# A change to a kernel

A Trainium2 kernel in raw Bass for eight cores. Each change is traced through the code before it is run; then its result is given, and at the end why.

## The inputs

From the reference program:

~~~python
kernel_name = 'mk_sandwich_d1_jaxref_1024_4a10fc'
def setup_inputs(seed: int = 0):
    np.random.seed(seed)
    _w = jnp.asarray
    def _L0_attn_setup():
        import jax, jax.numpy as jnp
        import numpy as np
        B, S, HID = (4, 1024, 1024)
        H, D = (16, 64)
        NEG_INF = -10000000000.0
        def rope_alternate(inputs, position, min_timescale=1.0, max_timescale=10000.0):
            d = inputs.shape[-1]
            half = d // 2
            fraction = 2.0 * jnp.arange(half, dtype=jnp.float32) / d
            timescale = min_timescale * (max_timescale / min_timescale) ** fraction
            sinusoid = position[:, :, None, None] / timescale
            sin, cos = (jnp.sin(sinusoid), jnp.cos(sinusoid))
            first, second = jnp.split(inputs, 2, axis=-1)
            return jnp.concatenate([(first * cos - second * sin).astype(inputs.dtype), (second * cos + first * sin).astype(inputs.dtype)], axis=-1)
        key = jax.random.key(seed)
        k1, k2, k3 = jax.random.split(key, 3)
        x = jax.random.normal(k1, (B, S, HID), dtype=jnp.float32)
        wqkv = jax.random.normal(k2, (HID, 3 * H * D), dtype=jnp.float32) * (1.0 / np.sqrt(HID))
        wo = jax.random.normal(k3, (H * D, HID), dtype=jnp.float32) * (1.0 / np.sqrt(H * D))
        return {'x': x, 'wqkv': wqkv, 'wo': wo}
    _L0_attn_in = _L0_attn_setup()
    def _L0_ffn_setup():
        import jax, jax.numpy as jnp
        import numpy as np
        HIDDEN = 1024
        INNER = 4096
        def _weight_quant(w):
            scale = 1.0 / jnp.clip(jnp.mean(jnp.abs(w)), 1e-05)
            wq = jnp.clip(jnp.round(w * scale), -1.0, 1.0) / scale
            return w + jax.lax.stop_gradient(wq - w)
        def _act_quant(x):
            scale = 127.0 / jnp.clip(jnp.max(jnp.abs(x), axis=-1, keepdims=True), 1e-05)
            xq = jnp.clip(jnp.round(x * scale), -128.0, 127.0) / scale
            return x + jax.lax.stop_gradient(xq - x)
        def _bitlinear(x, w):
            return jnp.einsum('bsi,oi->bso', _act_quant(x), _weight_quant(w))
        key = jax.random.key(seed)
        k0, k1, k2, k3 = jax.random.split(key, 4)
        x = jax.random.normal(k0, (4, 2048, HIDDEN), dtype=jnp.float32)
        w_gate = jax.random.normal(k1, (INNER, HIDDEN), dtype=jnp.float32) / np.sqrt(HIDDEN)
        w_up = jax.random.normal(k2, (INNER, HIDDEN), dtype=jnp.float32) / np.sqrt(HIDDEN)
        w_down = jax.random.normal(k3, (HIDDEN, INNER), dtype=jnp.float32) / np.sqrt(INNER)
        return {'x': x, 'w_gate': w_gate, 'w_up': w_up, 'w_down': w_down}
    _L0_ffn_in = _L0_ffn_setup()
    _d = {
        "L0_attn_x": _L0_attn_in["x"],
        "L0_attn_wqkv": _L0_attn_in["wqkv"],
        "L0_attn_wo": _L0_attn_in["wo"],
        "L0_ffn_w_gate": _L0_ffn_in["w_gate"],
        "L0_ffn_w_up": _L0_ffn_in["w_up"],
        "L0_ffn_w_down": _L0_ffn_in["w_down"],
    }
    _x0 = _d["L0_attn_x"]
    _d["L0_attn_x"] = jax.random.normal(jax.random.fold_in(jax.random.key(seed), 1), (4, 4096, 1024), dtype=_x0.dtype)
    del _x0
    return _d
~~~

## The kernel

This version passes the check below. Parts that the changes do not touch are left out, as marked.

~~~python
import numpy as np
import ml_dtypes
from contextlib import ExitStack
import concourse.bass as bass
import concourse.mybir as mybir
from concourse.bass_utils import run_bass_kernel_spmd
F32 = mybir.dt.float32
BF16 = mybir.dt.bfloat16
FP8 = mybir.dt.float8e4
AF = mybir.ActivationFunctionType
ALU = mybir.AluOpType
AX = mybir.AxisListType.X
B, S, DM, H, DH, INNER = 4, 4096, 1024, 16, 64, 4096
NT = 2048
NKB = S // 128
EPS = 1e-5
MAGIC = 12582912.0
PI = 3.14159274
C1 = 6.28125
C2 = 0.0019353071795864769
# ... lines 21 to 26 stand in the diff
    M_ORDER += chunks[:3] + ([(s_ - 1, None)] if s_ else []) + chunks[3:]
M_ORDER += [(3, None)]
NM = len(M_ORDER)
NG = 40
def rows_at(h, s_):
    return NM * h + M_ORDER.index((s_, None)) + 1
def group(n):
# ... lines 34 to 49 stand in the diff
    x_h = nc.dram_tensor("xp", [S, DM], F32, kind="ExternalInput")
    wk_h = nc.dram_tensor("wk", [DM, DM], F32, kind="ExternalInput")
    wq_h = nc.dram_tensor("wq", [DM, DM], F32, kind="ExternalInput")
    wv_h = nc.dram_tensor("wv", [DM, DM], F32, kind="ExternalInput")
    wo_h = nc.dram_tensor("wo", [DM, DM], F32, kind="ExternalInput")
    wg_h = nc.dram_tensor("wgt", [DM, INNER], F32, kind="ExternalInput")
    wu_h = nc.dram_tensor("wut", [DM, INNER], F32, kind="ExternalInput")
    wd_h = nc.dram_tensor("wdt", [INNER, DM], F32, kind="ExternalInput")
    mask_h = nc.dram_tensor("masks", [128, 512], BF16, kind="ExternalInput")
    pos_h = nc.dram_tensor("pos", [128, 1024], F32, kind="ExternalInput")
    frac_h = nc.dram_tensor("frac", [128, 1], F32, kind="ExternalInput")
    idn_h = nc.dram_tensor("ident", [128, 128], BF16, kind="ExternalInput")
    zero_h = nc.dram_tensor("zeros", [2, NT], BF16, kind="ExternalInput")
    out_h = nc.dram_tensor("out", [NT, DM], F32, kind="ExternalOutput")
# ... lines 64 to 74 stand in the diff
    acc = esP.enter_context(nc.psum_tensor("acc", [128, 512], F32))
    mp = [esP.enter_context(nc.psum_tensor("mp%d" % i, [128, 512], F32))
          for i in range(3)]
    esP.close()
    esP = ExitStack()
    esP.enter_context(nc.psum_tensor("sp_acc", [128, 2560], F32))
    mt = [esP.enter_context(nc.psum_tensor("mt%d" % i, [128, 1024], BF16))
          for i in range(3)]
    esP.close()
    lp = es.enter_context(nc.psum_tensor("lp", [128, 2048], F32))
    cp = es.enter_context(nc.psum_tensor("cp", [128, 1024], F32))
    dp = es.enter_context(nc.psum_tensor("dp", [128, 1024], F32))
    def sbuf(stack, name, shape, dt):
# ... lines 88 to 96 stand in the diff
    cc = sbuf(es, "cc", [128, 2], F32)
    esW = ExitStack()
    wt = sbuf(esW, "wt", [128, 2 * 2048], F32)
    esW.close()
    woS = sbuf(es, "woS", [128, 8 * 1024], BF16)
    esA = ExitStack()
    wkS = sbuf(esA, "wkS", [128, 8 * 1024], BF16)
    wqS = sbuf(esA, "wqS", [128, 8 * 1024], BF16)
    wvS = sbuf(esA, "wvS", [128, 8 * 1024], BF16)
    xin = sbuf(esA, "xin", [128, 4 * 1024], F32)
    xn = sbuf(esA, "xn", [128, 4 * 1024], BF16)
    xnT = sbuf(esA, "xnT", [128, 2 * 4096], BF16)
# ... lines 109 to 126 left out
    wgS = sbuf(es, "wgS", [128, 8 * 4096], FP8)
    wuS = sbuf(es, "wuS", [128, 8 * 4096], FP8)
    wdS = sbuf(es, "wdS", [128, 32 * 1024], FP8)
    w8S = [wgS, wuS, wdS]
# ... lines 131 to 141 stand in the diff
    nm = sbuf(esB, "nm", [128, 4], F32)
    tri = sbuf(esB, "tri", [128, 4 * 66], BF16)
    esB.close()
# ... lines 145 to 169 left out
    esC.close()
    def sem(name):
# ... lines 172 to 183 stand in the diff
    d_wt = [sem("d_wt0"), sem("d_wt1")]
    d_wu = [sem("d_wu0"), sem("d_wu1")]
# ... lines 186 to 191 stand in the diff
    d_wo = sem("d_wo")
    d_ct = [sem("d_ct0"), sem("d_ct1")]
# ... lines 194 to 197 left out
    g_cst = sem("g_cst")
# ... lines 199 to 202 left out
    g_kb = sem("g_kb")
    g_w8 = sem("g_w8")
    g_cn = sem("g_cn")
    g_r1 = sem("g_r1")
    g_r2 = sem("g_r2")
    g_r3 = sem("g_r3")
# ... lines 209 to 214 stand in the diff
    s_silu = sem("s_silu")
    s_qt = sem("s_qt")
    v_mv = sem("v_mv")
    v_xn = sem("v_xn")
    v_kr = sem("v_kr")
    v_qr = sem("v_qr")
    v_rot = sem("v_rot")
    v_wsum = sem("v_wsum")
    v_wsc = sem("v_wsc")
    v_m = sem("v_m")
    v_hl = sem("v_hl")
    v_rl = sem("v_rl")
# ... lines 227 to 236 left out
    v_dr = sem("v_dr")
    v_out = sem("v_out")
# ... lines 239 to 245 stand in the diff
    t_o = sem("t_o")
    t_g = sem("t_g")
    t_u = sem("t_u")
    t_dn = sem("t_dn")
    def weight_src(n):
        wi, r = divmod(n, 16)
        if wi < 2:
            src = w_in[wi].ap()[(r // 2) * 128:(r // 2 + 1) * 128,
                                (r % 2) * 2048:(r % 2 + 1) * 2048]
        else:
            src = w_in[2].ap()[r * 256:(r + 1) * 256, :].rearrange(
                "(a p) f -> p a f", p=128)
        return src, wi, r * 2048
    def wt_half(n):
        if n < 32:
            return wt[:, (n % 2) * 2048:(n % 2 + 1) * 2048]
# ... lines 262 to 282 stand in the diff
            e.wait_ge(v_rot, n + 1)
            if r < 4:
                dst = bass.AP(kt_h, g * 256 * S + c * 512,
                              [[S, 128], [128 * S, 2], [1, 512]])
                src = bass.AP(kst, p * 1024, [[4096, 128], [512, 2], [1, 512]])
            else:
                dst = bass.AP(qt_h, g * 256 * NT + c * 256,
                              [[NT, 128], [128 * NT, 2], [1, 256]])
                src = bass.AP(kst, p * 1024, [[4096, 128], [512, 2], [1, 256]])
            e.dma_start(dst, src).then_inc(d_ks[p], 16)
        for t in range(4):
# ... lines 294 to 309 stand in the diff
            e.wait_ge(d_ks[p], 16 * 2 * NCH)
# ... lines 311 to 317 stand in the diff
            if h >= 3:
                e.wait_ge(t_pv, NG * (h - 2))
            for half in range(2):
                r0 = (2 * g + half) * 128 + j * 32
                e.dma_start(kT[b][half * 32:half * 32 + 32, :],
                            kt_h.ap()[r0:r0 + 32, :]).then_inc(d_k[b], 16)
                e.dma_start(qT[b][half * 32:half * 32 + 32, :],
                            qt_h.ap()[r0:r0 + 32, :]).then_inc(d_k[b], 16)
            e.dma_start(qT[b][64:66, :], zero_h.ap()).then_inc(d_k[b], 16)
        def load_v(p):
# ... lines 328 to 346 stand in the diff
            e.dma_start(rb[:], bass.AP(rl_h, h * NT, [[0, 64], [1, NT]])
                        ).then_inc(d_rb, 16)
        def store_ctx(h):
            e.wait_ge(g_cn, h + 1)
# ... lines 351 to 370 stand in the diff
                load_v(h // 2 + 2)
        spread(H - 1)
        store_ctx(H - 1)
        e.wait_ge(d_ctx, 16 * H)
# ... lines 375 to 385 left out
        for i in range(-1, 18):
# ... lines 387 to 404 left out
            if 0 <= i < 16:
                if i >= 2:
                    e.wait_ge(t_dn, i - 1)
                for qh in range(4):
                    e.wait_ge(v_hq, 4 * i + qh + 1)
                    e.dma_start_transpose(
                        bass.AP(hqT, (i % 2) * 4096 + qh * 1024,
                                [[8192, 128], [128, 8], [1, 128]]),
                        hq[:, qh * 1024:(qh + 1) * 1024]).then_inc(d_hqT, 16)
        e.wait_ge(d_out[0], 16 * 8)
        e.wait_ge(d_out[1], 16 * 8)
# ... lines 416 to 422 stand in the diff
            e.dma_start(bass.AP(w_s, 0, [[8192, 128], [1024, 8], [1, 1024]]),
                        w.ap().rearrange("(a p) f -> p a f", p=128)
                        ).then_inc(done, 16)
        load_wx(wk_h, wkS, d_wk)
        def rstd(n, mv, o, rs, done):
            e.tensor_scalar(rs[:, o + 1:o + 2], mv[:, o + 1:o + 2], EPS, None,
                            ALU.add).then_inc(g_ve, 1)
            e.wait_ge(g_ve, n + 1)
            e.tensor_tensor(rs[:, o:o + 1], rs[:, o + 1:o + 2], cc[:, 0:1],
                            ALU.pow).then_inc(done, 1)
# ... lines 433 to 439 left out
        for i in range(2):
            a = ang[:, i * 1024:(i + 1) * 1024]
            e.tensor_scalar(a, pos[:], inv[:, 0:1], i * PI / 2, ALU.mult,
                            ALU.add).then_inc(g_an, 1)
            e.wait_ge(g_an, 6 * i + 1)
            e.tensor_scalar(trn[:], a, 0.15915494309189535, MAGIC, ALU.mult,
                            ALU.add).then_inc(g_an, 1)
            e.wait_ge(g_an, 6 * i + 2)
            e.tensor_scalar(tq[:], trn[:], -MAGIC, -C1, ALU.add,
                            ALU.mult).then_inc(g_an, 1)
            e.wait_ge(g_an, 6 * i + 3)
            e.tensor_tensor(a, a, tq[:], ALU.add).then_inc(g_an, 1)
            e.wait_ge(g_an, 6 * i + 4)
            e.tensor_scalar(tq[:], trn[:], -MAGIC, -C2, ALU.add,
                            ALU.mult).then_inc(g_an, 1)
            e.wait_ge(g_an, 6 * i + 5)
            e.tensor_tensor(a, a, tq[:], ALU.add).then_inc(g_an, 1)
# ... lines 457 to 462 left out
        e.wait_ge(t_v, NKB)
        e.wait_ge(s_ve, NKB)
        e.wait_ge(v_rot, 8 * NCH)
        for p in range(4):
# ... lines 467 to 475 stand in the diff
        def load_w(n):
            src = weight_src(n)[0]
# ... lines 478 to 493 stand in the diff
        def divide(h):
# ... lines 495 to 502 stand in the diff
        for h in range(H):
# ... lines 504 to 509 stand in the diff
                    wo_h.ap().rearrange("(p r) f -> r p f", r=128)
                    ).then_inc(d_wo, 16)
        divide(H - 1)
        e.wait_ge(d_ctx, 16 * H)
        for i in range(-1, 18):
# ... lines 515 to 521 left out
            if 0 <= k < 16:
# ... lines 523 to 526 left out
                e.drain()
                e.tensor_tensor(rs3[:, 2:3], rs3[:, 1:2], cc[:, 0:1],
                                ALU.pow)
                e.drain()
                e.tensor_tensor(rs3[:, 0:1], rs3[:, 2:3], sdv[:, o:o + 1],
                                ALU.mult).then_inc(g_r3, 1)
    def program_scalar(e):
        def load_w(n):
            if n >= 2:
                e.wait_ge(s_ws, n - 1)
            e.dma_start(wt_half(n), weight_src(n)[0]).then_inc(d_wt[n % 2], 16)
        def weight_sum(n):
            e.wait_ge(d_wt[n % 2], 16 * (n // 2 + 1))
# ... lines 540 to 547 stand in the diff
            e.dma_start(val_h.ap()[:, t * 1040:(t + 1) * 1040],
                        vst[:, p * 1040:(p + 1) * 1040]).then_inc(d_vs[p], 16)
        def values(t):
            p, j = t % 2, t % 4
            e.wait_ge(t_v, t + 1)
            if t >= 2:
# ... lines 554 to 564 stand in the diff
                         ang[:, i * 1024:(i + 1) * 1024],
# ... lines 566 to 575 left out
        e.wait_ge(g_cst, 1)
# ... lines 577 to 588 stand in the diff
            if h >= 2:
                e.wait_ge(g_cn, h - 1)
            e.activation(st[h % 2][0:65, s_ * 512:(s_ + 1) * 512],
# ... lines 592 to 597 stand in the diff
            e.wait_ge(t_qk, n + 1)
            if n >= 3:
                e.wait_ge(t_pv, n - 2)
            e.activation(
                bass.AP(pt, (n % 3) * 1024 + o,
                        [[3072, 128], [512, 2], [1, 512 - o]]),
                bass.AP(sp, (n % 2) * 1024 + o,
                        [[2048, 128], [512, 2], [1, 512 - o]]),
# ... lines 606 to 611 stand in the diff
            for c in range(8):
# ... lines 613 to 625 left out
    def program_vector(e):
        def stats(t):
# ... lines 628 to 635 left out
            e.drain()
# ... lines 637 to 661 stand in the diff
                e.wait_ge(t_q, 4 * c + j + 1)
# ... lines 663 to 672 stand in the diff
            e.tensor_tensor(a, fs, cs, ALU.mult)
            e.tensor_tensor(b, sf, sn, ALU.mult).then_inc(read, 1)
            if n >= 4:
                e.wait_ge(d_ks[p], 16 * (n // 4))
            e.drain()
# ... lines 678 to 682 left out
            e.drain().then_inc(v_rot, 1)
# ... lines 684 to 686 left out
        for c in range(NCH):
            for r in range(8):
                if c + 1 < NCH and r % 2 == 0:
                    stats(4 * (c + 1) + r // 2)
                if c == 0 and r == 0:
                    e.wait_ge(d_tab, 16 * 32)
# ... lines 693 to 717 stand in the diff
            e.wait_ge(t_m, n + 1)
            if c is None:
                e.tensor_copy(qT[h % 3][64:66, i * 512:(i + 1) * 512],
                              mt[n % 3][64:66, 0:512]).then_inc(v_m, 1)
            else:
                j, s_ = i % 4, i // 4
                w = 512 if i % 2 or c < i // 2 else 256
                if i % 4 == 0 and c == 0:
                    e.drain()
                e.reduce_max(mc[:, j * 8 + c:j * 8 + c + 1],
                             mp[n % 3][:, 0:w], axis=AX).then_inc(v_m, 1)
                if j == 3 and c == i // 2:
                    e.drain()
                    for a in range(2):
                        e.reduce_max(
# ... lines 733 to 735 left out
                            axis=AX, negate=True)
                    e.drain()
                    e.tensor_copy(bass.AP(tri, 64, [[264, 128], [66, 4]]),
                                  nm[:])
                    e.drain()
                    e.tensor_tensor(bass.AP(tri, 65, [[264, 128], [66, 4]]),
# ... lines 742 to 748 stand in the diff
        e.wait_ge(d_ctx, 16 * H)
        def stats_of(src, o, bs, mv, done):
            e.bn_stats(bs[:, 0:6], src[:, o:o + 512])
            e.bn_stats(bs[:, 6:12], src[:, o + 512:o + 1024])
            e.drain()
            e.bn_aggr(mv[:], bs[:]).then_inc(done, 1)
# ... lines 755 to 757 left out
        def front2(j):
# ... lines 759 to 761 left out
            e.tensor_scalar(x1, cp[:], mv1[:, 0:1], rs1[:, 0:1],
                            ALU.subtract, ALU.mult).then_inc(v_or, 1)
            e.wait_ge(d_xr[j % 2], 16 * (j // 2 + 1))
            e.drain()
            e.tensor_add(x1, x1, xr[:, (j % 2) * 1024:(j % 2 + 1) * 1024]
                         ).then_inc(v_x1, 1)
            e.drain()
            stats_of(x1b, o, bs2, mv2, v_mv2)
        def front3(j):
# ... lines 771 to 775 left out
            e.drain()
            e.reduce_max(qs[:, 0:1], zb[:], axis=AX,
                         apply_absolute_value=True)
            e.drain()
            e.tensor_scalar(qs[:, 1:2], qs[:, 0:1], 1e-5, None, ALU.max)
            e.drain()
# ... lines 782 to 784 left out
            e.drain().then_inc(v_sgu, 1)
            e.tensor_scalar(qs[:, 3:4], qs[:, 2:3], 127.0, None, ALU.mult)
            e.drain()
# ... lines 788 to 791 left out
            e.drain()
# ... lines 793 to 797 left out
        def last2(k):
# ... lines 799 to 803 left out
            e.tensor_scalar(ob, dp[:], mv3[:, 0:1], rs3[:, 0:1],
                            ALU.subtract, ALU.mult).then_inc(v_dr, 1)
            e.drain()
            e.tensor_add(ob, ob, x1b[:, (k % 4) * 1024:(k % 4 + 1) * 1024]
                         ).then_inc(v_out, 1)
        def h_chunk(i, c):
# ... lines 810 to 813 left out
            e.scalar_tensor_tensor(
# ... lines 815 to 817 left out
                ALU.mult, ALU.mult).then_inc(v_h, 1)
        def h_max(half):
            e.drain()
# ... lines 821 to 823 left out
        def h_quant(i):
            o = (i % 4) * 2
            e.drain()
            e.tensor_max(hs[:, 2:3], hs[:, 0:1], hs[:, 1:2])
            e.drain()
            e.tensor_scalar(hs[:, 3:4], hs[:, 2:3], 1e-5, None, ALU.max)
            e.drain()
# ... lines 831 to 833 left out
            e.drain()
            e.tensor_scalar(hs[:, 5:6], hs[:, 4:5], 127.0, None,
                            ALU.mult).then_inc(v_hsc, 1)
# ... lines 837 to 840 left out
            for qh in range(4):
                e.wait_ge(s_qt, 4 * i + qh + 1)
                e.tensor_scalar(hq[:, qh * 1024:(qh + 1) * 1024],
                                hbuf[:, qh * 1024:(qh + 1) * 1024],
                                MAGIC, None, ALU.subtract).then_inc(v_hq, 1)
            e.drain()
# ... lines 847 to 871 left out
        for k in (14, 15):
            last1(k)
# ... lines 874 to 930 stand in the diff
            i, c = M_ORDER[r]
            k, q = kT[h % 3], qT[h % 3]
            if n >= 3:
                e.wait_ge(v_m, n - 2)
            if c is None:
                e.wait_ge(v_hl, 4 * h + i + 1)
                for j in range(4):
                    x = e.transpose(mt[n % 3][0:66, j * 128:(j + 1) * 128],
                                    tri[:, j * 66:(j + 1) * 66], idn[:])
                x.then_inc(t_m, 1)
                return
            if r == 0:
# ... lines 943 to 950 stand in the diff
                             start=False, stop=True)
            x.then_inc(t_m, 1)
        def scores(n):
            h, s_, m = group(n)
            k, q = kT[h % 3], qT[h % 3]
            j = max(0, m - 4 * s_)
            if m == 0:
                e.wait_ge(v_m, rows_at(h, s_))
            if n >= 2:
                e.wait_ge(s_exp, n - 1)
            for a in range(2):
# ... lines 962 to 969 stand in the diff
                                 msk[:, a * 128:(a + 1) * 128], start=False,
                                 stop=True)
            x.then_inc(t_qk, 1)
        def context(n):
            h, s_, m = group(n)
            o = max(0, m - 4 * s_) * 128
            if m == 0 and h % 2 == 0 and s_ == 0:
                e.wait_ge(d_v[h // 2 % 2], 16 * (h // 4 + 1))
            if m == 0 and n > 0:
                e.wait_ge(s_ev, 4 * h + s_)
            e.wait_ge(s_exp, n + 1)
            for a in range(2):
# ... lines 982 to 988 stand in the diff
            x.then_inc(t_pv, 1)
# ... lines 990 to 992 left out
        for n in range(NG * H):
            if n + 1 < NG * H:
# ... lines 995 to 1004 left out
        e.wait_ge(s_ev, 4 * H)
# ... lines 1006 to 1017 left out
        def gate_up(ti):
            e.wait_ge(d_xqT, 16 * (ti + 1))
            for c in range(8):
# ... lines 1021 to 1023 left out
                for w, o, done in ((wgS, 0, t_g), (wuS, 1024, t_u)):
# ... lines 1025 to 1031 left out
                    i.then_inc(done, 1)
# ... lines 1033 to 1046 left out
        e.wait_ge(g_w8, NWT)
# ... lines 1048 to 1120 left out
~~~

## The check

Each version is built for the chip and then run in the instruction-level simulator with its race detector on. The run must end, and the outputs must be finite and agree with the reference within bounds. A version can fail by a data race, a semaphore race, a deadlock, NaN or inf, wrong values, a read of memory that it has not written, or a refusal by the build. The simulator fills memory that was never written with NaN and refuses most reads of bytes that still belong to an earlier tile.

## Change 1, to the kernel above

~~~diff
--- before.py
+++ after.py
@@ -21,6 +21,8 @@
 MASKED = -8e10
 NCH = 8
 NWT = 48
+NWA = 24
+NWB = 4 * (NWT - NWA)
 M_ORDER = []
 for s_ in range(4):
     chunks = [(4 * s_ + j, c) for j in range(4) for c in range((4 * s_ + j) // 2 + 1)]
@@ -34,16 +36,21 @@
     h, r = divmod(n, NG)
     s_ = 0 if r < 4 else 1 if r < 12 else 2 if r < 24 else 3
     return h, s_, r - 2 * s_ * (s_ + 1)
+COST = [0.0]
+for r_ in range(NG):
+    s_, m_ = group(r_)[1:]
+    COST.append(COST[-1] + (4.0 if m_ < 4 * s_ else 4.5 - (m_ - 4 * s_)))
 def maxima_at(n):
     h, r = divmod(n, NG)
     if h == 0 and r < 24:
         s_ = group(n)[1]
         a, b, r0, k = rows_at(0, s_), rows_at(0, s_ + 1), 2 * s_ * (s_ + 1), 4 * s_ + 4
-        return a + (b - a) * (r - r0) // k
-    if h == 0:
-        a = rows_at(0, 3)
-        return a + (2 * NM - a) * (r - 24) // 16
-    return min(NM * (h + 1) + NM * r // NG, NM * H)
+    elif h == 0:
+        a, b, r0, k = rows_at(0, 3), 2 * NM, 24, 16
+    else:
+        a, b, r0, k = NM * (h + 1), NM * (h + 2), 0, NG
+    done = (COST[r] - COST[r0]) / (COST[r0 + k] - COST[r0])
+    return min(a + int((b - a) * done), NM * H)
 def build_nc():
     nc = bass.Bass("TRN2", target_bir_lowering=False)
     es = ExitStack()
@@ -64,11 +71,15 @@
     kt_h = nc.dram_tensor("kt", [8 * 128, S], BF16, kind="Internal")
     qt_h = nc.dram_tensor("qt", [8 * 128, NT], BF16, kind="Internal")
     val_h = nc.dram_tensor("v", [128, NKB * 1040], BF16, kind="Internal")
+    ls_h = nc.dram_tensor("ls", [H, NT], F32, kind="Internal")
     rl_h = nc.dram_tensor("rl", [H, NT], F32, kind="Internal")
+    ws_h = nc.dram_tensor("ws", [128, 3], F32, kind="Internal")
     ctx_h = nc.dram_tensor("ctx", [128, 8 * NT], BF16, kind="Internal")
     w_in = [wg_h, wu_h, wd_h]
     esP = ExitStack()
-    pj = esP.enter_context(nc.psum_tensor("pj", [128, 4096], F32))
+    pj = esP.enter_context(nc.psum_tensor("pj", [128, 3072], F32))
+    tp = [esP.enter_context(nc.psum_tensor("tp%d" % i, [128, 1024], BF16))
+          for i in range(2)]
     esP.close()
     esP = ExitStack()
     sp = esP.enter_context(nc.psum_tensor("sp", [128, 2048], F32))
@@ -88,9 +99,10 @@
         return stack.enter_context(nc.sbuf_tensor(name, shape, dt))
     idn = sbuf(es, "idn", [128, 128], BF16)
     msk = sbuf(es, "msk", [128, 512], BF16)
-    onesf = sbuf(es, "onesf", [128, 128], F32)
-    wsum = sbuf(es, "wsum", [128, NWT], F32)
-    wst3 = sbuf(es, "wst3", [128, 4], F32)
+    wsum = sbuf(es, "wsum", [128, NWA + NWB], F32)
+    wpt = sbuf(es, "wpt", [128, 4], F32)
+    wal = sbuf(es, "wal", [128, 3 * 128], F32)
+    wtot = sbuf(es, "wtot", [128, 4], F32)
     wsc = sbuf(es, "wsc", [128, 4], F32)
     wm = sbuf(es, "wm", [128, 4], F32)
     wm127 = sbuf(es, "wm127", [128, 4], F32)
@@ -131,11 +143,12 @@
     esB = ExitStack()
     kT = [sbuf(esB, "kT%d" % i, [128, S], BF16) for i in range(3)]
     qT = [sbuf(esB, "qT%d" % i, [128, NT], BF16) for i in range(3)]
-    vP = [sbuf(esB, "vP%d" % i, [128, NKB * 130], BF16) for i in range(2)]
+    vP = [sbuf(esB, "vP%d" % i, [128, NKB * 130 + 64], BF16) for i in range(2)]
     pt = sbuf(esB, "pt", [128, 3 * 1024], BF16)
     st = [sbuf(esB, "st%d" % i, [128, NT], F32) for i in range(2)]
-    lg = sbuf(esB, "lg", [128, 512], F32)
-    rg = sbuf(esB, "rg", [128, 512], F32)
+    lg = sbuf(esB, "lg", [128, 2 * 16], F32)
+    rg = sbuf(esB, "rg", [128, 2 * 16], F32)
+    wb = sbuf(esB, "wb", [128, 2 * 512], F32)
     rb = sbuf(esB, "rb", [64, NT], F32)
     cn = sbuf(esB, "cn", [64, NT], BF16)
     mc = sbuf(esB, "mc", [128, 32], F32)
@@ -172,12 +185,12 @@
         return es.enter_context(nc.semaphore(name))
     d_frac = sem("d_frac")
     d_pos = sem("d_pos")
-    d_cst = sem("d_cst")
+    d_idn = sem("d_idn")
+    d_msk = sem("d_msk")
     d_wk = sem("d_wk")
     d_wq = sem("d_wq")
     d_wv = sem("d_wv")
     d_x = [sem("d_x%d" % i) for i in range(4)]
-    d_xt = [sem("d_xt0"), sem("d_xt1")]
     d_tab = sem("d_tab")
     d_ks = [sem("d_ks%d" % i) for i in range(4)]
     d_vs = [sem("d_vs0"), sem("d_vs1")]
@@ -186,6 +199,10 @@
     d_k = [sem("d_k%d" % i) for i in range(3)]
     d_v = [sem("d_v0"), sem("d_v1")]
     d_l = [sem("d_l0"), sem("d_l1")]
+    d_lg = [sem("d_lg0"), sem("d_lg1")]
+    d_wb = [sem("d_wb0"), sem("d_wb1")]
+    d_wp = sem("d_wp")
+    d_wa = sem("d_wa")
     d_rl = sem("d_rl")
     d_rb = sem("d_rb")
     d_ctx = sem("d_ctx")
@@ -209,6 +226,8 @@
     s_inv = sem("s_inv")
     s_tab = sem("s_tab")
     s_ws = sem("s_ws")
+    s_wb = sem("s_wb")
+    s_xt = sem("s_xt")
     s_ve = sem("s_ve")
     s_exp = sem("s_exp")
     s_ev = sem("s_ev")
@@ -239,7 +258,7 @@
     t_k = sem("t_k")
     t_q = sem("t_q")
     t_v = sem("t_v")
-    t_ws = sem("t_ws")
+    t_tp = sem("t_tp")
     t_m = sem("t_m")
     t_qk = sem("t_qk")
     t_pv = sem("t_pv")
@@ -262,21 +281,13 @@
         return bass.AP(wt, (n % 2) * 2048, [[4096, 128], [1024, 2], [1, 1024]])
     def program_sync(e):
         e.dma_start(frac[:], frac_h.ap()).then_inc(d_frac, 16)
+        e.dma_start(idn[:], idn_h.ap()).then_inc(d_idn, 16)
         def load_x(t):
             if t >= 4:
                 e.wait_ge(v_xn, t - 3)
             e.dma_start(xin[:, (t % 4) * 1024:(t % 4 + 1) * 1024],
                         x_h.ap()[t * 128:(t + 1) * 128, :]
                         ).then_inc(d_x[t % 4], 16)
-        def turn(t):
-            c, j = divmod(t, 4)
-            e.wait_ge(v_xn, t + 1)
-            if c >= 2:
-                e.wait_ge(t_v, 4 * (c - 1))
-            e.dma_start_transpose(
-                bass.AP(xnT, (c % 2) * 4096 + j * 128,
-                        [[8192, 128], [512, 8], [1, 128]]),
-                xn[:, j * 1024:(j + 1) * 1024]).then_inc(d_xt[c % 2], 16)
         def store_rot(n):
             c, r = divmod(n, 8)
             g, p = r % 4, n % 4
@@ -294,16 +305,13 @@
             load_x(t)
         e.dma_start(pos[:], pos_h.ap()).then_inc(d_pos, 16)
         for t in range(4):
-            turn(t)
             load_x(t + 4)
-        e.dma_start(idn[:], idn_h.ap()).then_inc(d_cst, 16)
-        e.dma_start(msk[:], mask_h.ap()).then_inc(d_cst, 16)
+        e.dma_start(msk[:], mask_h.ap()).then_inc(d_msk, 16)
         for c in range(NCH):
             for r in range(8):
                 store_rot(8 * c + r)
                 if r % 2 == 0 and c + 1 < NCH:
                     t = 4 * (c + 1) + r // 2
-                    turn(t)
                     if t + 4 < NKB:
                         load_x(t + 4)
         for p in range(4):
@@ -311,7 +319,7 @@
         e.wait_ge(d_vs[0], 16 * 2 * NCH)
         e.wait_ge(d_vs[1], 16 * 2 * NCH)
         e.wait_ge(t_v, NKB)
-        e.wait_ge(s_ws, NWT)
+        e.wait_ge(s_ws, NWA)
         def load_kq(h):
             g, j = divmod(h, 4)
             b = h % 3
@@ -328,19 +336,34 @@
             if p >= 2:
                 e.wait_ge(t_pv, 2 * NG * (p - 1))
             e.dma_start(
-                bass.AP(vP[p % 2], 0, [[NKB * 130, 128], [130, NKB], [1, 130]]),
+                bass.AP(vP[p % 2], 0, [[NKB * 130 + 64, 128], [130, NKB], [1, 130]]),
                 bass.AP(val_h, p * 130, [[NKB * 1040, 128], [1040, NKB], [1, 130]])
             ).then_inc(d_v[p % 2], 16)
         def sums(h, s_):
             e.wait_ge(s_ev, 4 * h + s_ + 1)
-            e.dma_start(lg[32 * (h % 2) + s_:32 * (h % 2) + s_ + 1, :],
+            e.dma_start(ls_h.ap()[h:h + 1, s_ * 512:(s_ + 1) * 512],
                         st[h % 2][64:65, s_ * 512:(s_ + 1) * 512]
                         ).then_inc(d_l[h % 2], 16)
+        def load_sums(h):
+            p = h % 2
+            e.wait_ge(d_l[p], 64 * (h // 2 + 1))
+            if h >= 2:
+                e.wait_ge(v_rl, h - 1)
+            e.dma_start(lg[:, p * 16:(p + 1) * 16],
+                        bass.AP(ls_h, h * NT, [[16, 128], [1, 16]])
+                        ).then_inc(d_lg[p], 16)
+        def scale_sums(n):
+            e.wait_ge(v_wsum, n + 1)
+            e.dma_start(ws_h.ap(), wpt[:, 0:3]
+                        ).then_inc(d_wp, 16)
+            e.wait_ge(d_wp, 16 * (n + 1))
+            e.dma_start(wal[:], bass.AP(ws_h, 0, [[0, 128], [1, 384]])
+                        ).then_inc(d_wa, 16)
         def spread(h):
             e.wait_ge(v_rl, h + 1)
-            r0 = 32 * (h % 2)
-            e.dma_start(bass.AP(rl_h, h * NT, [[512, 4], [1, 512]]),
-                        rg[r0:r0 + 4, :]).then_inc(d_rl, 16)
+            e.dma_start(bass.AP(rl_h, h * NT, [[16, 128], [1, 16]]),
+                        rg[:, (h % 2) * 16:(h % 2) * 16 + 16]
+                        ).then_inc(d_rl, 16)
             e.wait_ge(d_rl, 16 * (h + 1))
             if h > 0:
                 e.wait_ge(g_cn, h)
@@ -351,20 +374,25 @@
             e.dma_start(ctx_h.ap()[(h % 2) * 64:(h % 2) * 64 + 64,
                                    (h // 2) * NT:(h // 2 + 1) * NT],
                         cn[:]).then_inc(d_ctx, 16)
+        e.wait_ge(g_kb, 1)
         load_kq(0)
         load_kq(1)
         load_v(0)
+        scale_sums(0)
         load_kq(2)
         load_v(1)
         for h in range(H):
             sums(h, 0)
             if h > 0:
                 spread(h - 1)
+            if h == 5:
+                scale_sums(1)
             sums(h, 1)
             if h > 0:
                 store_ctx(h - 1)
             sums(h, 2)
             sums(h, 3)
+            load_sums(h)
             if h + 3 < H:
                 load_kq(h + 3)
             if h % 2 == 1 and h // 2 + 2 < 8:
@@ -416,7 +444,6 @@
     def program_gpsimd(e):
         e.memset(cc[:, 0:1], -0.5)
         e.memset(cc[:, 1:2], MAGIC)
-        e.memset(onesf[:], 1.0)
         e.memset(bass.AP(vst, 64, [[2080, 128], [65, 32], [1, 1]]), 1.0)
         e.drain().then_inc(g_cst, 1)
         def load_wx(w, w_s, done):
@@ -467,9 +494,14 @@
             e.wait_ge(d_ks[p], 16 * 2 * NCH)
         e.wait_ge(d_vs[0], 16 * 2 * NCH)
         e.wait_ge(d_vs[1], 16 * 2 * NCH)
-        e.wait_ge(s_ws, NWT)
+        e.wait_ge(s_ws, NWA)
         for b in range(3):
-            e.memset(kT[b][64:66, :], 1.0)
+            e.memset(kT[b][64:128, :], 1.0)
+            e.drain()
+            e.memset(qT[b][64:128, :], 0.0)
+            e.drain()
+        for b in range(2):
+            e.memset(vP[b][:, NKB * 130:NKB * 130 + 64], 0.0)
             e.drain()
         e.memset(tri[:], 0.0)
         e.drain().then_inc(g_kb, 1)
@@ -478,16 +510,24 @@
             e.dma_start(wt_half(n), src).then_inc(d_wu[n % 2], 16)
         def ternary(n):
             src, wi, o = weight_src(n)
-            w = wt[:, (n % 2) * 2048:(n % 2 + 1) * 2048]
             e.wait_ge(d_wu[n % 2], 16 * (n // 2 + 1))
-            e.tensor_scalar(w, w, wsc[:, wi:wi + 1], MAGIC, ALU.mult, ALU.add)
-            e.drain()
-            e.tensor_scalar(w, w, MAGIC + 1.0, MAGIC - 1.0, ALU.min, ALU.max)
-            e.drain()
-            e.tensor_scalar(w, w, -MAGIC, 1.0, ALU.add, ALU.mult)
-            e.drain()
-            e.tensor_copy(w8S[wi][:, o:o + 2048], w,
-                          saturate=False).then_inc(g_w8, 1)
+            w = [wt[:, i:i + 512] for i in range((n % 2) * 2048,
+                                                 (n % 2) * 2048 + 2048, 512)]
+            for i in range(4):
+                e.tensor_scalar(w[i], w[i], wsc[:, wi:wi + 1], MAGIC,
+                                ALU.mult, ALU.add)
+            e.drain()
+            for i in range(4):
+                e.tensor_scalar(w[i], w[i], MAGIC + 1.0, MAGIC - 1.0, ALU.min,
+                                ALU.max)
+            e.drain()
+            for i in range(4):
+                e.tensor_scalar(w[i], w[i], -MAGIC, 1.0, ALU.add, ALU.mult)
+            e.drain()
+            for i in range(4):
+                x = e.tensor_copy(w8S[wi][:, o + i * 512:o + (i + 1) * 512],
+                                  w[i], saturate=False)
+            x.then_inc(g_w8, 1)
             e.drain()
             if n + 2 < NWT:
                 load_w(n + 2)
@@ -495,8 +535,11 @@
             e.wait_ge(d_rb, 16 * (h + 1))
             if h > 0:
                 e.wait_ge(d_ctx, 16 * h)
-            e.tensor_tensor(cn[:], st[h % 2][0:64, :], rb[:],
-                            ALU.mult).then_inc(g_cn, 1)
+            for i in range(0, NT, 512):
+                x = e.tensor_tensor(cn[:, i:i + 512], st[h % 2][0:64, i:i + 512],
+                                    rb[:, i:i + 512], ALU.mult)
+            x.then_inc(g_cn, 1)
+            e.drain()
         e.wait_ge(v_wsc, 1)
         load_w(0)
         load_w(1)
@@ -504,6 +547,8 @@
             ternary(3 * h)
             if h > 0:
                 divide(h - 1)
+            if h == 5:
+                e.wait_ge(v_wsc, 2)
             ternary(3 * h + 1)
             ternary(3 * h + 2)
         e.dma_start(bass.AP(woS, 0, [[8192, 128], [1024, 8], [1, 1024]]),
@@ -540,8 +585,18 @@
             e.drain()
             e.activation(wab[:], wt[:, (n % 2) * 2048:(n % 2 + 1) * 2048],
                          AF.Abs, accum_out=wsum[:, n:n + 1]).then_inc(s_ws, 1)
-            if n + 2 < NWT:
+            if n + 2 < NWA:
                 load_w(n + 2)
+        def turned(t):
+            c, j = divmod(t, 4)
+            e.wait_ge(t_tp, t + 1)
+            if c >= 2:
+                e.wait_ge(t_v, 4 * (c - 1))
+            e.activation(
+                bass.AP(xnT, (c % 2) * 4096 + j * 128,
+                        [[8192, 128], [512, 8], [1, 128]]),
+                bass.AP(tp[t % 2], 0, [[1024, 128], [128, 8], [1, 128]]),
+                AF.Copy).then_inc(s_xt, 1)
         def store_v(t):
             p = t % 2
             e.wait_ge(s_ve, t + 1)
@@ -554,11 +609,14 @@
                 e.wait_ge(d_vs[p], 16 * (t // 2))
             e.activation(
                 bass.AP(vst, p * 1040, [[2080, 128], [65, 16], [1, 64]]),
-                bass.AP(pj, j * 1024, [[4096, 128], [64, 16], [1, 64]]),
+                bass.AP(pj, (2 + j) % 3 * 1024,
+                        [[3072, 128], [64, 16], [1, 64]]),
                 AF.Copy).then_inc(s_ve, 1)
         e.wait_ge(d_frac, 16)
         e.activation(inv[:], frac[:], AF.Exp,
                      scale=-9.210340371976184).then_inc(s_inv, 1)
+        for t in range(4):
+            turned(t)
         for i in range(2):
             e.wait_ge(g_red, i + 1)
             e.activation(tab[:, i * 1024:(i + 1) * 1024],
@@ -577,12 +635,16 @@
         load_w(0)
         load_w(1)
         for c in range(NCH):
-            for n in range(6 * c, 6 * c + 6):
-                weight_sum(n)
+            for j in range(3):
+                weight_sum(3 * c + j)
+                if c + 1 < NCH:
+                    turned(4 * c + 4 + j)
             for t in range(4 * c, 4 * c + 4):
                 values(t)
                 if t > 0:
                     store_v(t - 1)
+                if t == 4 * c and c + 1 < NCH:
+                    turned(4 * c + 7)
         store_v(NKB - 1)
         def evacuate(h, s_):
             e.wait_ge(t_pv, NG * h + 2 * (s_ + 1) * (s_ + 2))
@@ -592,6 +654,24 @@
                          acc[0:65, :], AF.Copy).then_inc(s_ev, 1)
         e.wait_ge(d_vs[0], 16 * 2 * NCH)
         e.wait_ge(d_vs[1], 16 * 2 * NCH)
+        def load_wb(x):
+            n, q = NWA + x // 4, x % 4
+            src = weight_src(n)[0]
+            src = src[:, q * 512:(q + 1) * 512] if n < 32 else \
+                src[:, q // 2, q % 2 * 512:q % 2 * 512 + 512]
+            e.dma_start(wb[:, x % 2 * 512:x % 2 * 512 + 512], src
+                        ).then_inc(d_wb[x % 2], 16)
+        def piece_sum(x):
+            if x > 0:
+                e.wait_ge(s_wb, x)
+            if x + 1 < NWB:
+                load_wb(x + 1)
+            e.wait_ge(d_wb[x % 2], 16 * (x // 2 + 1))
+            w = wb[:, x % 2 * 512:x % 2 * 512 + 512]
+            e.activation(w, w, AF.Abs, accum_out=wsum[:, NWA + x:NWA + x + 1]
+                         ).then_inc(s_wb, 1)
+        e.wait_ge(g_kb, 1)
+        load_wb(0)
         for n in range(NG * H):
             h, s_, m = group(n)
             o = max(0, m - 4 * s_) * 128
@@ -606,6 +686,8 @@
                 AF.Exp, scale=0.125).then_inc(s_exp, 1)
             if m == 0 and n > 0:
                 evacuate(h if s_ else h - 1, (s_ - 1) % 4)
+            if n % 2 == 1 and n // 2 < NWB:
+                piece_sum(n // 2)
         evacuate(H - 1, 3)
         for i in range(16):
             e.wait_ge(v_sgu, i + 1)
@@ -637,25 +719,25 @@
             e.bn_aggr(mva[:, p * 2:p * 2 + 2],
                       bsa[:, p * 12:p * 12 + 12]).then_inc(v_mv, 1)
         def normalise(t):
-            p, c = t % 2, t // 4
+            p = t % 2
             x = (t % 4) * 1024
             e.wait_ge(g_rs, t + 1)
-            if c >= 1:
-                e.wait_ge(d_xt[(c - 1) % 2], 64 * ((c - 1) // 2 + 1))
+            if t >= 4:
+                e.wait_ge(t_tp, t - 3)
             e.tensor_scalar(xn[:, x:x + 1024], xin[:, x:x + 1024],
                             mva[:, p * 2:p * 2 + 1], rsa[:, p * 2:p * 2 + 1],
                             ALU.subtract, ALU.mult).then_inc(v_xn, 1)
         def rotate(c, r):
             n, p = 8 * c + r, r % 4
             j = r % 4
+            b = r % 3 * 1024
             if r < 4:
                 e.wait_ge(t_k, 4 * c + j + 1)
                 w, read = 512, v_kr
                 cs = bass.AP(cosT, c * 512, [[S, 128], [0, 2], [1, 512]])
                 sn = bass.AP(sinT, c * 512, [[S, 128], [0, 2], [1, 512]])
-                fs = bass.AP(pj, j * 1024, [[4096, 128], [512, 2], [1, 512]])
-                sf = bass.AP(pj, j * 1024 + 512,
-                             [[4096, 128], [-512, 2], [1, 512]])
+                fs = bass.AP(pj, b, [[3072, 128], [512, 2], [1, 512]])
+                sf = bass.AP(pj, b + 512, [[3072, 128], [-512, 2], [1, 512]])
                 a = bass.AP(t1, 0, [[1024, 128], [512, 2], [1, 512]])
                 b = bass.AP(t2, 0, [[1024, 128], [512, 2], [1, 512]])
             else:
@@ -663,10 +745,10 @@
                 w, read = 256, v_qr
                 cs = bass.AP(cosT, c * 512, [[S, 128], [0, 2], [256, 2], [1, 128]])
                 sn = bass.AP(sinT, c * 512, [[S, 128], [0, 2], [256, 2], [1, 128]])
-                fs = bass.AP(pj, j * 1024,
-                             [[4096, 128], [512, 2], [128, 2], [1, 128]])
-                sf = bass.AP(pj, j * 1024 + 512,
-                             [[4096, 128], [-512, 2], [128, 2], [1, 128]])
+                fs = bass.AP(pj, b,
+                             [[3072, 128], [512, 2], [128, 2], [1, 128]])
+                sf = bass.AP(pj, b + 512,
+                             [[3072, 128], [-512, 2], [128, 2], [1, 128]])
                 a = bass.AP(t1, 0, [[1024, 128], [512, 2], [128, 2], [1, 128]])
                 b = bass.AP(t2, 0, [[1024, 128], [512, 2], [128, 2], [1, 128]])
             e.drain()
@@ -693,25 +775,33 @@
                 rotate(c, r)
                 if c + 1 < NCH and r % 2 == 0:
                     normalise(4 * (c + 1) + r // 2)
-        e.wait_ge(s_ws, NWT)
-        e.reduce_sum(wst3[:, 0:3],
-                     bass.AP(wsum, 0, [[NWT, 128], [16, 3], [1, 16]]),
-                     axis=AX)
-        e.memset(wst3[:, 3:4], 0.0)
-        e.drain().then_inc(v_wsum, 1)
-        e.wait_ge(t_ws, 1)
-        e.tensor_scalar(wm[:], pj[:, 0:4], 1.0 / (INNER * DM), 1e-5, ALU.mult,
-                        ALU.max)
-        e.drain()
-        e.reciprocal(wsc[:], wm[:]).then_inc(v_wsc, 1)
-        e.tensor_scalar(wm127[:], wm[:], 1.0 / 127.0, None, ALU.mult)
+        def weight_scales(n):
+            e.wait_ge(d_wa, 16 * (n + 1))
+            e.reduce_sum(wtot[:, n:3],
+                         bass.AP(wal, n, [[384, 128], [1, 3 - n], [3, 128]]),
+                         axis=AX)
+            e.drain()
+            e.tensor_scalar(wm[:, n:3], wtot[:, n:3], 1.0 / (INNER * DM),
+                            1e-5, ALU.mult, ALU.max)
+            e.drain()
+            e.reciprocal(wsc[:, n:3], wm[:, n:3])
+            e.tensor_scalar(wm127[:, n:3], wm[:, n:3], 1.0 / 127.0, None,
+                            ALU.mult)
+            e.drain().then_inc(v_wsc, 1)
+        def partition_sums(cols):
+            for i, (a, b) in enumerate(cols):
+                e.reduce_sum(wpt[:, i:i + 1], wsum[:, a:b], axis=AX)
+            e.drain().then_inc(v_wsum, 1)
+        e.wait_ge(s_ws, NWA)
+        partition_sums(((0, 16), (16, 24), (16, 24)))
         e.wait_ge(g_kb, 1)
         def reciprocals(h):
-            r0 = 32 * (h % 2)
-            e.wait_ge(d_l[h % 2], 64 * (h // 2 + 1))
+            p = h % 2
+            e.wait_ge(d_lg[p], 16 * (h // 2 + 1))
             if h >= 2:
                 e.wait_ge(d_rl, 16 * (h - 1))
-            e.reciprocal(rg[r0:r0 + 4, :], lg[r0:r0 + 4, :]).then_inc(v_rl, 1)
+            e.reciprocal(rg[:, p * 16:(p + 1) * 16],
+                         lg[:, p * 16:(p + 1) * 16]).then_inc(v_rl, 1)
         for n in range(NM * H):
             h, r = divmod(n, NM)
             i, c = M_ORDER[r]
@@ -742,7 +832,14 @@
                                     nm[:],
                                     bass.AP(tri, 64, [[264, 128], [66, 4]]),
                                     ALU.subtract).then_inc(v_hl, 1)
-            if h >= 2 and r == 12:
+            if n == NM:
+                weight_scales(0)
+            if h == 6 and r == 2:
+                e.wait_ge(s_wb, NWB)
+                partition_sums(((0, 16), (16, 56), (56, 120)))
+            if h == 6 and r == 50:
+                weight_scales(1)
+            if h >= 2 and r == 24:
                 reciprocals(h - 2)
         reciprocals(H - 2)
         reciprocals(H - 1)
@@ -874,57 +971,91 @@
             last2(k)
     def program_tensor(e):
         e.wait_ge(d_wk, 16)
+        def turn(t):
+            e.wait_ge(v_xn, t + 1)
+            if t >= 2:
+                e.wait_ge(s_xt, t - 1)
+            for k in range(8):
+                o = (t % 4) * 1024 + k * 128
+                i = e.transpose(tp[t % 2][:, k * 128:(k + 1) * 128],
+                                xn[:, o:o + 128], idn[:])
+            i.then_inc(t_tp, 1)
         def project(w, rhs, o, col, width):
             for k in range(8):
                 i = e.matmul(pj[:, o:o + width],
                              w[:, k * 1024 + col:k * 1024 + col + 128],
                              rhs(k), start=(k == 0), stop=(k == 7))
             return i
+        e.wait_ge(d_idn, 16)
+        for t in range(4):
+            turn(t)
+        e.wait_ge(d_wk, 16)
         for c in range(NCH):
             x0 = (c % 2) * 4096
-            e.wait_ge(d_xt[c % 2], 64 * (c // 2 + 1))
+            e.wait_ge(s_xt, 4 * (c + 1))
             def all_tokens(k):
                 return xnT[:, x0 + k * 512:x0 + (k + 1) * 512]
             def own_tokens(k):
                 return bass.AP(xnT, x0 + k * 512,
                                [[8192, 128], [256, 2], [1, 128]])
-            for g in range(4):
-                if c > 0:
-                    e.wait_ge(s_ve, 4 * (c - 1) + g + 1)
+            def keys(g):
+                if g < 3 and c > 0:
+                    e.wait_ge(s_ve, 4 * (c - 1) + g + 2)
+                elif g == 3:
+                    e.wait_ge(v_kr, 4 * c + 1)
                 for half in range(2):
-                    i = project(wkS, all_tokens, g * 1024 + half * 512,
+                    i = project(wkS, all_tokens, g % 3 * 1024 + half * 512,
                                 g * 256 + half * 128, 512)
                 i.then_inc(t_k, 1)
-            if c == 0:
-                e.wait_ge(d_wq, 16)
-            for g in range(4):
-                e.wait_ge(v_kr, 4 * c + g + 1)
+            def queries(g):
+                if g < 3:
+                    e.wait_ge(v_kr, 4 * c + g + 2)
+                else:
+                    e.wait_ge(v_qr, 4 * c + 1)
                 for half in range(2):
-                    i = project(wqS, own_tokens, g * 1024 + half * 512,
+                    i = project(wqS, own_tokens,
+                                (4 + g) % 3 * 1024 + half * 512,
                                 g * 256 + half * 128, 256)
                 i.then_inc(t_q, 1)
-            if c == 0:
-                e.wait_ge(d_wv, 16)
-            for j in range(4):
-                e.wait_ge(v_qr, 4 * c + j + 1)
+            def values(j):
+                if j < 3:
+                    e.wait_ge(v_qr, 4 * c + j + 2)
+                else:
+                    e.wait_ge(s_ve, 4 * c + 1)
                 for half in range(2):
+                    o = (8 + j) % 3 * 1024 + half * 512
                     for k in range(8):
                         i = e.matmul(
-                            pj[:, j * 1024 + half * 512:
-                               j * 1024 + (half + 1) * 512],
+                            pj[:, o:o + 512],
                             xnT[:, x0 + k * 512 + j * 128:
                                 x0 + k * 512 + (j + 1) * 128],
                             wvS[:, k * 1024 + half * 512:
                                 k * 1024 + (half + 1) * 512],
                             start=(k == 0), stop=(k == 7))
                 i.then_inc(t_v, 1)
-        e.wait_ge(v_wsum, 1)
-        e.wait_ge(g_cst, 1)
+            def turn_next(j):
+                if c + 1 < NCH:
+                    turn(4 * (c + 1) + j)
+            for g in range(3):
+                keys(g)
+            turn_next(0)
+            keys(3)
+            if c == 0:
+                e.wait_ge(d_wq, 16)
+            queries(0)
+            turn_next(1)
+            queries(1)
+            queries(2)
+            turn_next(2)
+            queries(3)
+            if c == 0:
+                e.wait_ge(d_wv, 16)
+            values(0)
+            turn_next(3)
+            for j in range(1, 4):
+                values(j)
         e.wait_ge(s_ve, NKB)
-        e.matmul(pj[:, 0:4], onesf[:], wst3[:], start=True,
-                 stop=True).then_inc(t_ws, 1)
-        e.wait_ge(v_wsc, 1)
-        e.wait_ge(d_cst, 32)
+        e.wait_ge(d_msk, 16)
         e.wait_ge(g_kb, 1)
         def maxima(n):
             h, r = divmod(n, NM)
@@ -943,8 +1074,8 @@
                 e.wait_ge(d_k[h % 3], 80 * (h // 3 + 1))
             last = c == i // 2
             w = 512 if i % 2 or not last else 256
-            x = e.matmul(mp[n % 3][:, 0:w], q[0:66, i * 128:(i + 1) * 128],
-                         k[0:66, c * 512:c * 512 + w], start=True,
+            x = e.matmul(mp[n % 3][:, 0:w], q[:, i * 128:(i + 1) * 128],
+                         k[:, c * 512:c * 512 + w], start=True,
                          stop=not last)
             if last:
                 x = e.matmul(mp[n % 3][:, w - 256:w], idn[:], msk[:, 256:512],
@@ -962,8 +1093,8 @@
                 kb = 2 * m + a
                 o = (n % 2) * 1024 + a * 512
                 x = e.matmul(sp[:, o + j * 128:o + 512],
-                             k[0:66, kb * 128:(kb + 1) * 128],
-                             q[0:66, s_ * 512 + j * 128:(s_ + 1) * 512],
+                             k[:, kb * 128:(kb + 1) * 128],
+                             q[:, s_ * 512 + j * 128:(s_ + 1) * 512],
                              start=True, stop=m < 4 * s_)
                 if m >= 4 * s_:
                     x = e.matmul(sp[:, o + j * 128:o + (j + 1) * 128], idn[:],
@@ -982,7 +1113,7 @@
                 kb = 2 * m + a
                 po = (n % 3) * 1024 + a * 512
                 vo = kb * 130 + (h % 2) * 65
-                x = e.matmul(acc[0:65, o:512], vP[h // 2 % 2][:, vo:vo + 65],
+                x = e.matmul(acc[:, o:512], vP[h // 2 % 2][:, vo:vo + 128],
                              pt[:, po + o:po + 512],
                              start=(m == 0 and a == 0),
                              stop=(m == 4 * s_ + 3 and a == 1))
~~~

### Trace

1. Hunks in order.
- Constants: `NWA = 24`, `NWB = 96`. `maxima_at` follows `COST`.
- DRAM: `ls_h`, `ws_h`.
- PSUM: `pj` shrinks to 3072 columns; two bf16 `tp` tiles are added.
- SBUF: `onesf` and `wst3` go; `wpt`, `wal`, `wtot`, `wb` come; `wsum` is 120 wide; `lg` and `rg` are 32 wide; `vP` gains 64 columns.
- Semaphores: `d_cst` splits into `d_idn`/`d_msk`; `d_xt` and `t_ws` go; `d_lg`, `d_wb`, `d_wp`, `d_wa`, `s_wb`, `s_xt`, `t_tp` come.
- Sync: the DMA transposes of `xn` go; `load_sums` and `scale_sums` come.
- GpSimd: wider memsets; `ternary` and `divide` in 512-column pieces.
- Scalar: `turned`, `load_wb`, `piece_sum`.
- Vector: three-slot rotate, `weight_scales`, `partition_sums`.
- Tensor: `turn`, three-slot projections, 128-row attention operands.

2. `maxima_at`. `group` is defined above `COST`, and `COST` has 41 entries. The largest index is 24+16 = 40. At r = r0, `done` is 0, so n = 40h gives NM*(h+1) as before. For head 0, r = 0, 4, 12, 24 give `rows_at(0, s_)`, also as before. Rows required by a `scores` with m = 0 are therefore promised at the same n. NM = 72+4 = 76. The calling loop is partly left out, but its anchor values are unchanged.

3. PSUM size and slots. `pj` is 6 banks and `tp` is 2, so all 8 are used. Is a slot overwritten before its reader finishes? Per chunk the twelve items are k0-3, q0-3, v0-3 in slot index%3.
- k3 (slot 0) waits `v_kr` 4c+1.
- q0 (slot 1) waits 4c+2, q1 waits 4c+3, q2 (slot 0, after k3) waits 4c+4.
- q3 (slot 1, after q0) waits `v_qr` 4c+1; v0, v1, v2 wait 4c+2, 4c+3, 4c+4.
- v3 (slot 2, after v0) waits `s_ve` 4c+1.
- The next chunk's k0 (slot 0, after v1) waits `s_ve` 4(c-1)+2; k1 and k2 wait +3 and +4.

Readers use `r % 3 * 1024` and `(2 + j) % 3`, and (8+j)%3 equals (2+j)%3. In `rotate` the integer `b` is consumed by `fs` and `sf` before `b` becomes an AP. This closes.

4. Transposes. `tp` is bf16 and so are its input and identity, as the Trainium skill's PSUM page requires (a transpose writes the input dtype). Eight 128-column outputs are 2 KiB, one bank, each of even length and 4-byte aligned. `turn(t)` waits `v_xn` t+1 and, from t = 2, `s_xt` t-1. `normalise(4)` waits `t_tp` 1 before reusing xn slot 0. `turned(8)` waits `t_v` 4, so chunk 0 has been read before xnT half 0 is replaced. A chunk waits `s_xt` 4(c+1). `idn` is covered by `d_idn` and `msk` by `d_msk`.

5. Could the phase-A streams deadlock? For c = 0 the tensor queue runs k0-k2, then turn(4). That needs normalise(4), after rotate(0,0), which of the projections needs only k0 and also waits `d_tab`. turn(5) needs rotate(0,2); turn(6) needs rotate(0,4), i.e. q0; turn(7) needs rotate(0,6), i.e. q2. Each is issued earlier. turn(7) also needs `s_xt` 6, i.e. turned(5), which scalar runs before values(0). Scalar's turned(7) follows values(0), and the tensor queue issues v0 before turn(7). v3 waits `s_ve` 1, which precedes turned(7). At c = 7 no turns are issued. The prologue's turned(0..3) comes after `s_inv`. The gpsimd lines that form the first `g_rs` are left out; the printed lines show no dependency on `s_tab`.

6. Handover to attention. `kT`/`qT` rows 64:128 and the `vP` pad are written before `g_kb`. Sync now waits `e.wait_ge(g_kb, 1)` before `load_kq(0)`, so the zero DMA to rows 64:66 follows the memset. Extra rows multiply 1 by 0, which is finite. The largest `vo+128` is 31*130+65+128 = 4223, within 4224; the columns in between are loaded by `load_v` or zeroed. Acc rows 65:127 are never evacuated. `mp[1]` and `mp[2]` cover the old `tp` banks, but `s_xt` 32 was waited at c = 7.

7. Weight sums. Scalar runs 8*3 = 24 whole sums, then pieces x = 0..95 at odd n up to 191. Weight 1 is columns 16..23 and 24..55, matching `(16, 56)`; weight 2 is 56..119. `load_wb(x+1)` waits `s_wb` x, meaning piece x-1 has finished with the slot; each `d_wb` has one DMA in flight. For n >= 32 the source is indexed `src[:, q // 2, ...]`, giving 128x512.

8. Scales. `scale_sums(0)` stores wpt, waits `d_wp`, broadcasts 384 values, and weight_scales(0) waits `d_wa` 16. The `wal` AP, step 3 by 128, sums each column over partitions. Columns 1 and 2 are provisional; does ternary read them? `ternary(16)` follows `e.wait_ge(v_wsc, 2)`, and ternary(15) is still weight 0. In the second round wpt is rewritten after vector waited `d_wa` 16, which follows `d_wp` 16. The wal read is drained before `v_wsum` 2.

9. Does the second round form a cycle? Sync, in h = 5, waits `s_ev` 21, then `v_rl` 5 from vector's (6, 24), then `v_wsum` 2 from (6, 2). Vector at (6, 2) waits `s_wb` 96, done by scalar n = 191, while head-6 maxima start at n = 200. Vector at (6, 24) waits load_sums(4), issued in sync's h = 4. Vector at (6, 50) waits `d_wa` 32, which needs only the earlier vector steps and evacuate(5, 0), near n = 204. Row 50 is issued much later than that. GpSimd executes divide(4) before waiting `v_wsc` 2, and spread(4) needs only `g_cn` 4. No cycle.

10. Softmax sums. Four stores give 64 on `d_l`; `load_sums` waits that, and from h = 2 waits `v_rl` h-1 before refilling its `lg` slot. `rg` reuse waits `d_rl` 16*(h-1). The tail runs reciprocals(14), spread(14), load_sums(15), reciprocals(15), spread(15): each need is met in that order. Both DRAM patterns are [[16, 128], [1, 16]].

11. Pieces on GpSimd. In `ternary` the four pieces are disjoint, with `e.drain()` between stages. Only the last copy increments `g_w8`. The GPSIMD page says each core takes instructions in order and completion needs all eight cores, so the last completion covers the earlier pieces. `divide` is alike.

12. Space. esB: kT 24576, qT 12288, vP 16896, pt 6144, st 16384, lg+rg 256, wb 4096, rb 8192, cn 4096, mc+nm+tri 672, in all 93600. Add the three FP8 weights 98304, woS 16384 and small es tensors about 3384: 211672 bytes. The SBUF page's usable space is about 208 KiB, leaving about 1.2 KB before padding of small tensors, some 150 bytes. Left-out lines could add persistent buffers or a larger esC; that cannot be summed.

13. Forecast. No printed line yields a race, cycle or unwritten read. The riskiest new access is the provisional wsc columns, closed by `e.wait_ge(v_wsc, 2)` ahead of `ternary(16)`. The remaining doubt is the tight SBUF total. A pass is expected.

Verdict before the run: it passes the check (chance of passing: 82 in 100).

### Result

The version passed the check. It also gave the right result on a Trainium2 chip.

## Why change 1 passed

A near version deadlocked:

~~~text
DeadlockException: Deadlock detected!
simulate(): machine quiescent with 5 timeline(s) still parked — deadlock:
  Core 0: DVE waits for ACT, ACT waits for PE, PE waits for DVE.
  Core 0: DVE is stuck at I-4418 (EventSemaphore, just before kernel.py:793): s_wb (Sem161) is 93 and must be >= 96. ACT I-9208 (Activation, kernel.py:671) would add 1, but comes 9 instructions after I-9199, where ACT is stuck; 2 more instructions would add to it.
[cut]
~~~

From that version to this one:

~~~diff
--- before.py
+++ after.py
@@ -383,9 +383,9 @@
         load_v(1)
         for h in range(H):
-            if h == 4:
-                scale_sums(1)
             sums(h, 0)
             if h > 0:
                 spread(h - 1)
+            if h == 5:
+                scale_sums(1)
             sums(h, 1)
             if h > 0:
@@ -545,9 +545,9 @@
         load_w(1)
         for h in range(H):
-            if h == 5:
-                e.wait_ge(v_wsc, 2)
             ternary(3 * h)
             if h > 0:
                 divide(h - 1)
+            if h == 5:
+                e.wait_ge(v_wsc, 2)
             ternary(3 * h + 1)
             ternary(3 * h + 2)
@@ -778,13 +778,13 @@
         def weight_scales(n):
             e.wait_ge(d_wa, 16 * (n + 1))
-            e.reduce_sum(wtot[:, 0:3],
-                         bass.AP(wal, 0, [[384, 128], [1, 3], [3, 128]]),
+            e.reduce_sum(wtot[:, n:3],
+                         bass.AP(wal, n, [[384, 128], [1, 3 - n], [3, 128]]),
                          axis=AX)
             e.drain()
-            e.tensor_scalar(wm[:, 0:3], wtot[:, 0:3], 1.0 / (INNER * DM),
+            e.tensor_scalar(wm[:, n:3], wtot[:, n:3], 1.0 / (INNER * DM),
                             1e-5, ALU.mult, ALU.max)
             e.drain()
-            e.reciprocal(wsc[:, 0:3], wm[:, 0:3])
-            e.tensor_scalar(wm127[:, 0:3], wm[:, 0:3], 1.0 / 127.0, None,
+            e.reciprocal(wsc[:, n:3], wm[:, n:3])
+            e.tensor_scalar(wm127[:, n:3], wm[:, n:3], 1.0 / 127.0, None,
                             ALU.mult)
             e.drain().then_inc(v_wsc, 1)
@@ -835,8 +835,8 @@
             if n == NM:
                 weight_scales(0)
-            if h == 5 and r == 40:
+            if h == 6 and r == 2:
                 e.wait_ge(s_wb, NWB)
                 partition_sums(((0, 16), (16, 56), (56, 120)))
-            if h == 5 and r == 70:
+            if h == 6 and r == 50:
                 weight_scales(1)
             if h >= 2 and r == 24:
~~~

The place most easily broken is Vector's `e.wait_ge(s_wb, NWB)` among the maxima, because Scalar's pieces follow groups whose scores Tensor issues in one queue with the maxima rows, and those rows need Vector's `v_m`. Piece x runs at group 2x+1, so the 96th (x = 95) comes at group 191.

The near version waited at `if h == 5 and r == 40:`. There `maxima_at` promises 44 head-5 rows at group 184 and 46 at group 185. Tensor's row n waits `v_m` n-2. Row (5, 44) is n = 424 and needs 422, but Vector parked after the 421st. Tensor therefore stops, so Scalar gets no further scores; `s_wb` at 93 puts Scalar past its piece of group 185 (x = 92) and short of the one at group 187. The message agrees: `s_wb (Sem161) is 93 and must be >= 96`, with three additions still behind Scalar's stuck instruction. Its cycle is DVE on ACT, ACT on PE, PE on DVE. The exact Tensor wait is not printed.

Here `if h == 6 and r == 2:` holds the wait. `maxima_at` returns 456, the end of head 5, at group 200 and counts head-6 rows only from group 201 on, after all 96 pieces have their scores. The second wait, `weight_scales(1)` at row 50, is promised by group 228, while `scale_sums(1)` comes after `s_ev` 21, added at Scalar's group 204, and after `spread(4)`, whose `v_rl` 5 comes from row 24, promised by group 214.

The rule, that a wait must not sit ahead of work its own increments depend on, comes from the code and the message.

The trace in hindsight. The forecast was right. Step 9 decided it, setting group 191 against group 200; the loop that calls `maxima_at` is left out, so that rested on the printed function.

Step 9 has one false "only". "spread(4) needs only g_cn 4": it also waits `v_rl` 5, which the same step counts earlier, and `d_rl` 80. Its other "only", for `d_wa` 32, holds: `evacuate(5, 0)` itself waits `g_cn` 4 and `t_pv` 204, which cover Sync's `g_cn` 4 and the `t_pv` 200 of `load_kq(7)`. Its n = 200 for the head-6 maxima is a bound: by the printed function the first such row is counted at 201.

Step 13 named `wsc` as riskiest; the near run failed at the `s_wb` wait instead.

The result settles step 12's open SBUF total and the left-out `g_rs` lines of step 5.

To carry over. When a wait is placed inside a stream that other engines must keep draining, as this one among the maxima rows, compare the group that yields its last increment with the group at which the stalled rows are first needed.
